# A change to a kernel

A Trainium2 kernel in raw Bass. Each change is traced through the code before it is run; then its result is given, and at the end why.

## The inputs

From the reference program:

~~~python
kernel_name = 'mk_adaln_attn_ffn_d1_seqx_r4_2db937'
~~~

The reference program's inputs, by name, type and shape:

~~~text
x: float32 [32, 64, 1024]
cond_128: float32 [32, 128]
fside_S_0: float32 [64]
L0_cond_W0: float32 [128, 128]
L0_cond_b0: float32 [128]
L0_cond_W1: float32 [128, 128]
L0_cond_b1: float32 [128]
L0_cond_W2: float32 [128, 8]
L0_cond_b2: float32 [8]
L0_cond_weight: float32 [8, 64, 64, 1]
L0_cond_bias_k: float32 [8, 64]
L0_attn_w_attn: float32 [3072, 1024]
L0_attn_w_proj: float32 [1024, 1024]
L0_attn_adapter_wte: float32 [10, 1024]
L0_attn_gating: float32 [1]
L0_cond2_weight: float32 [64, 16, 9]
L0_cond2_c_weight: float32 [64, 128]
L0_ffn_W_base: float32 [1024, 1024]
L0_ffn_b_base: float32 [1024]
L0_ffn_W_router: float32 [8, 1024]
L0_ffn_A: float32 [8, 16, 1024]
L0_ffn_B: float32 [8, 1024, 16]
~~~

## The kernel

This version passes the check below. Parts that the changes do not touch are left out, as marked.

~~~python
from contextlib import ExitStack
import numpy as np
import concourse.bass as bass
from concourse import mybir
F32 = mybir.dt.float32
F32R = mybir.dt.float32r
U32 = mybir.dt.uint32
ALU = mybir.AluOpType
ACT = mybir.ActivationFunctionType
AX = mybir.AxisListType.X
ds = bass.ds
P = 128
NB, NC, L = 32, 64, 1024
TOK = NB * NC
HD = 32
GH = P // HD
NG = L // P
UT = 512
NU = TOK // UT
UB = UT // NC
UP = UB // 2
KC = L // P
NP = NB // 2
NA = 10
NE, RANK = 8, 16
NM = 8
OB = NC * NM // P
TAPS, CG = 9, 16
PH = 8
CONV = NC // CG
NF = L + NE * RANK + NE
SCALE = 1.0 / float(np.sqrt(HD))
ASCALE = 1.0 / float(np.sqrt(L))
LORA_SCALE = 32 / RANK
HALF_SWAP = [(i + HD // 2) % HD for i in range(HD)]
Q_, K_, V_ = 0, 1, 2
MLP_COLS = (NB, P, 1, P, 1, NM, NC)
MIX_COLS = (OB * NC, OB, P // NM)
DMA_RING = 1024
def wait(eng, sem, value):
    if not isinstance(value, int) or value > 0:
        eng.wait_ge(sem, value)
def split_passes(hi_l, lo_l, hi_r, lo_r):
    return ((hi_l, hi_r), (hi_l, lo_r), (lo_l, hi_r))
class Space:
    def __init__(self, nc, prefix, at):
        self.nc, self.prefix, self.at = nc, prefix, at
    def take(self, name, shape, dt=F32):
        t = self.nc.alloc_sbuf_tensor_at(f"{self.prefix}_{name}", shape, dt, offset=self.at)
        self.at += -(-int(np.prod(shape[1:])) * 4 // 32) * 32
        return t
def split_columns(t, widths):
    ends = np.cumsum(widths)
    return [t[:, int(e - w):int(e)] for w, e in zip(widths, ends)]
def mixing(nc, ctx, d, psum, z, z_f, ctx_dram, first_weights, at):
    wst, whi, wlo, whi_f, w_in, w_hi, w_lo = first_weights
    NX = UP
    DC = 3
    bank = [psum[:, 512 * i:512 * (i + 1)] for i in range(8)]
    sb = Space(nc, "m", at).take
    def sem(name):
        return ctx.enter_context(nc.semaphore(name))
# ... lines 63 to 106 left out
    NCONST = 4
    zbank = [bank[6 - 2 * j:8 - 2 * j] for j in range(NX)]
    agg_psum, aggb_psum = bank[2:4], bank[0:2]
    def turns(eng, turn, between=None):
        turn(0)
        if between:
            between()
        for it in range(1, NP // NX):
            turn(it)
# ... lines 116 to 133 left out
    def tensor(pe):
        pe.wait_ge(mlp_in, 16)
        pe.matmul(bank[0][:, 0:NB], w0, condT, start=True, stop=True).then_inc(mlp_mm, 1)
        pe.matmul(bank[1][0:NB, 2 * NB:2 * NB + NC], condT, cwT, start=True, stop=True).then_inc(ctx_mm, 1)
        pe.wait_ge(mlp_act, 1)
        pe.matmul(bank[0][:, 64:64 + NB], w1, h0[:], start=True, stop=True).then_inc(mlp_mm, 1)
        pe.wait_ge(mlp_act, 2)
        pe.wait_ge(consts, 16 * NCONST)
        pe.wait_ge(ones_set, 1)
        pe.matmul(bank[0][0:NB, 128:128 + NM], h1[:], w2, start=True, stop=False)
        pe.matmul(bank[0][0:NB, 128:128 + NM], ones[0:1, 0:NB], b2[:], start=False, stop=True).then_inc(mlp_mm, 1)
        pe.wait_ge(soft, 5)
        pe.matmul(bank[1][:, 0:NB], att_wide[:].rearrange("b o k -> b (o k)"), ident[:], start=True, stop=True
                  ).then_inc(att_turned, 1)
        pe.wait_ge(att_spread, 1)
        for n in range(OB):
# ... lines 150 to 153 left out
            if n % 2:
                mm.then_inc(agg_mm, 1)
        pe.wait_ge(bias_wide, 1)
        for n in range(OB):
            wait(pe, aggb_copied[n % 2], n // 2)
            pe.matmul(aggb_psum[n % 2][:], biask_wide[:, n, :], att_sel[:].rearrange("p b o i -> p (b o i)"),
                      start=True, stop=True).then_inc(aggb_mm, 1)
        pe.wait_ge(agg_copied, 4)
        def turn(it):
            for j in range(NX):
# ... lines 164 to 168 left out
                for c in range(KC):
                    mm = pe.matmul(zbank[j][c // 4][:, (c % 4) * P:(c % 4 + 1) * P],
                                   xbuf[j][:, c * P:(c + 1) * P],
                                   aggT[:, ds(it * NX + j, 1), :, :].rearrange("p a b o -> p (a b o)"),
                                   start=True, stop=True)
                mm.then_inc(z_mm[j], 1)
        turns(pe, turn)
    def z_place(z, it, j, part, c0, c1):
        return z[:, ds(it, 1), part, c0:c1, j * P:(j + 1) * P].rearrange("p a c t -> p (a c) t")
    def agg_copy(copy, q, b):
        return copy(aggT[NC * b:NC * (b + 1), :, b, 32 * q:32 * q + 32].rearrange("p b o -> p o b"),
                    agg_psum[q][NC * b:NC * (b + 1), :].rearrange("p (o b) -> p o b", b=NP))
    def bias_copy(copy, n):
        o = P // NM
        return copy(aggb[:].rearrange("p (i b o) -> p b o i", b=2, o=NC)[:, :, n * o:(n + 1) * o, :],
                    aggb_psum[n % 2][:].rearrange("p (b o i) -> p b o i", b=2, i=NP))
    def scalar(act):
# ... lines 186 to 192 left out
        for b in range(2):
            agg_copy(lambda o, i: act.activation(o, i, ACT.Copy), 0, b).then_inc(agg_copied, 1)
        for n in range(1, OB, 2):
            act.wait_ge(aggb_mm, n + 1)
            bias_copy(lambda o, i: act.activation(o, i, ACT.Copy), n).then_inc(aggb_copied[1], 1)
        def split_weights():
            act.wait_ge(w_in, 16)
            for x in (K_, Q_, V_):
                act.activation(whi[:, :, x, :], wst[:, :, x, :], ACT.Copy).then_inc(w_hi[x], 1)
        def turn(it):
            for j in range(NX):
                act.wait_ge(z_sum[j], it + 1)
                act.activation(z_place(z, it, j, 0, 0, KC), zt[j][:], ACT.Copy).then_inc(z_hi[j], 1)
        turns(act, turn, split_weights)
    def z_lo(eng, it, j, c0, c1):
        return eng.tensor_tensor(z_place(z, it, j, 1, c0, c1), zt[j][:, c0:c1, :], z_place(z_f, it, j, 0, c0, c1),
                                 ALU.subtract)
    def gpsimd(pool):
        pool.memset(aggT[:], 0.0).then_inc(cleared, 1)
        def turn(it):
            for j in range(NX):
                pool.wait_ge(z_hi[j], it + 1)
                z_lo(pool, it, j, DC, KC).then_inc(z_lo_pool[j], 1)
        turns(pool, turn)
    def vector(dve):
# ... lines 218 to 221 left out
        dve.wait_ge(ctx_mm, 1)
        dve.tensor_tensor(ctx_bias[:], bank[1][0:NB, 2 * NB:2 * NB + NC], fside[:], ALU.add).then_inc(ctx_set, 1)
        dve.wait_ge(mlp_mm, 3)
        dve.reduce_max(stat[:, 0:1], bank[0][0:NB, 128:128 + NM], AX).then_inc(soft, 1)
# ... lines 226 to 249 left out
        def split_weights(names):
            for x in names:
                dve.wait_ge(w_hi[x], 1)
                dve.tensor_tensor(wlo[:, :, x, :], wst[:, :, x, :], whi_f[:, :, x, :], ALU.subtract
                                  ).then_inc(w_lo[x], 1)
        def make_lo(it, j):
            dve.wait_ge(z_hi[j], it + 1)
            z_lo(dve, it, j, 0, DC).then_inc(z_lo_dve[j], 1)
# ... lines 258 to 277 left out
def program(nc, d, psum, z, zbase, y_dram, x1_dram, ctx_dram, weights, out):
    wst, whi, wlo, whi_f, w_in, w_hi, w_lo = weights
    bank = [psum[:, 512 * i:512 * (i + 1)] for i in range(8)]
    with ExitStack() as ctx:
        def sem(name):
            return ctx.enter_context(nc.semaphore(name))
        Z = 2 * KC * UT * 4
# ... lines 285 to 306 left out
        both = Space(nc, "", adapters.at)
# ... lines 308 to 325 left out
        vbd = sb("vbd", [P, UP, 2, 2, 2 * HD])
        prob = [sb(f"prob{t}", [P, 8, NC]) for t in range(2)]
        pT = [sb(f"pT{t}", [P, UP, P]) for t in range(2)]
# ... lines 329 to 342 left out
        ysb = sb("ysb", [P, UT])
# ... lines 344 to 363 left out
        NST = 3
        wf_raw = [raw0[:], raw1[:], raw2[:]]
        PL = 5
        WF_DVE = (2, 5, 7)
        bS, bPT, bY, bAD, bQ, bK, bV = bank[0:2], bank[2], bank[3], bank[4], bank[5], bank[6], bank[7]
        AKT, AVS = 2 * P, 3 * P
        AR = GH * NA
        bF, bC, bP, bT = psum[:, 0:3 * 512], psum[:, 3 * 512:5 * 512], psum[:, 5 * 512:7 * 512], psum[:, 7 * 512:8 * 512]
        CW = 388
        cuts = [(512 * i, CW * i, min(CW * (i + 1), NF)) for i in range(3)]
        HID = 512 * 2 + L - 2 * CW
# ... lines 375 to 379 left out
        turned = {Q_: sem("a_q_turned"), K_: sem("a_k_turned")}
        rotated = {Q_: sem("a_q_rotated"), K_: sem("a_k_rotated")}
        rot_step = sem("a_rot_step")
        kbd_set = sem("a_kbd_set")
# ... lines 384 to 401 left out
        ainv = sem("a_ainv")
        agated = sem("a_agated")
        aprobs = sem("a_aprobs")
        a_tr = sem("a_a_tr")
        aT_copied = sem("a_aT_copied")
        akv_mm = sem("a_akv_mm")
        akv_copied = sem("a_akv_copied")
        avs_set = sem("a_avs_set")
        avh_set = sem("a_avh_set")
        aweighted = sem("a_aweighted")
        aprob_hi = sem("a_aprob_hi")
        ak_tr = sem("a_ak_tr")
        akbd_set = sem("a_akbd_set")
        avbd_set = sem("a_avbd_set")
        y_mm = sem("a_y_mm")
        y_copied = sem("a_y_copied")
        y_out = sem("a_y_out")
        NCONST, NCLEAR, NFCONST = 10, 5, 3
        fconsts = sem("f_consts")
        edges = sem("f_edges")
        wp_in = sem("f_wp_in")
        wp_hi = sem("f_wp_hi")
        wp_lo_pool = sem("f_wp_lo_pool")
        wp_lo_dve = sem("f_wp_lo_dve")
        wf_in = [sem(f"f_wf_in{i}") for i in range(NST)]
        wf_hi_set = sem("f_wf_hi")
        wf_lo_pool = sem("f_wf_lo_pool")
        wf_lo_dve = sem("f_wf_lo_dve")
        ctxb_in = sem("f_ctxb_in")
        y_in = sem("f_y_in")
        y_hi = sem("f_y_hi")
# ... lines 433 to 460 left out
            nc, ctx, d, psum, z, z[:, :, :, :, :].bitcast(F32), ctx_dram, weights, adapters_at)
        mix_sync, mix_gpsimd, mix_tensor, mix_scalar, mix_vector = parts
        def wait_z(eng, units):
            eng.wait_ge(z_lo_pool[UP - 1], units)
            eng.wait_ge(z_lo_dve[UP - 1], units)
        block = ctx.enter_context(nc.Block())
        def first(g, u):
            return isinstance(g, int) and g == 0 and u == 0
        def last(g):
            return isinstance(g, int) and g == NG - 1
        def refill(g, u):
            return u == NU - 1 and not last(g)
        def wf_lo_count(i):
            made = [k for k in range(i + 1) if (k in WF_DVE) == (i in WF_DVE)]
            return (wf_lo_dve if i in WF_DVE else wf_lo_pool), len(made)
        @block.sync
        def _(sp):
            mix_sync(sp)
            wait_z(sp, NU)
            for dst, src in ((wte, "wteT"), (cosT, "cos"), (sinT, "sin"), (mask, "mask"), (ident, "ident"),
                             (gate, "gate"), (asel, "asel"), (amask, "amask"), (afold, "afold"), (alow, "alow")):
                sp.dma_start(dst[:], d[src]).then_inc(consts, 16)
            for dst, src in ((iota, "iota"), (loraB, "loraB"), (toep, "toep")):
                sp.dma_start(dst[:], d[src]).then_inc(fconsts, 16)
            def store_y(g, u):
                sp.wait_ge(y_copied, NU * g + u + 1)
                sp.dma_start(y_dram[u * UP:(u + 1) * UP, :, ds(g, 1), :].rearrange("i p a t -> p i (a t)"),
                             ysb[:].rearrange("p (i t) -> p i t", i=UP)).then_inc(y_out, 16)
            def load_wf(i):
                if i >= NST:
                    sp.wait_ge(*wf_lo_count(i - NST))
                sp.dma_start(wf_raw[i % NST], d["wffnT"][i]).then_inc(wf_in[i % NST], 16)
            def load_y(p):
                wait(sp, y_lo, p)
                sp.dma_start(yst[:], y_dram[ds(p, 1)].rearrange("a p k t -> p (a k) t")).then_inc(y_in, 16)
            def load_x(p):
                wait(sp, x1_set, p)
                sp.dma_start(xt[:], d["x"][ds(p * 2, 2)].rearrange("b c l -> (b c) l")).then_inc(x_in, 16)
            def early(u):
                if u == 1:
                    sp.wait_ge(mm_done[V_], NU * (NG - 1) + 1)
                    for c in range(KC):
                        sp.dma_start(wp_raw[:, c, :], d["wprojT"][c]).then_inc(wp_in, 16)
                if u == NU - 1:
                    sp.wait_ge(wp_lo_pool, PL)
                    sp.wait_ge(y_out, 16 * (NU * (NG - 1) + 1))
                    load_y(0)
                    load_x(0)
                    sp.wait_ge(wp_lo_dve, KC - PL)
                    load_wf(0)
            def unit_step(g, u):
                if last(g):
                    early(u)
                if not first(g, u):
                    store_y(*((g, u - 1) if u else (g - 1, NU - 1)))
                if u == 2 and not last(g):
                    for x in (Q_, K_, V_):
                        sp.wait_ge(w_lo[x], g + 1)
                    sp.dma_start(wst[:], d["wqkvT"][ds(g + 1, 1)].rearrange("a p k x c -> p (a k) x c")
                                 ).then_inc(w_in, 16)
            def put_aside(p):
                sp.wait_ge(x1_set, p + 1)
                sp.dma_start(x1_dram[ds(p, 1)].rearrange("a t l -> (a t) l"), x1[:]).then_inc(x1_out, 16)
            def spread(p):
                sp.wait_ge(x1_out, 16 * (p + 1))
                wait(sp, conv_mm, 2 * p)
                for f in range(PH):
                    q, u = (f - TAPS // 2) % PH, int(f < TAPS // 2)
                    sp.dma_start(x8[CG * f:CG * (f + 1), :, u:u + L // PH],
                                 x1_dram[ds(p, 1)].rearrange("a (g c) (q m) -> (a c) g q m", c=CG, q=PH)[:, :, q, :]
                                 ).then_inc(x8_in, 16)
            def store_out(p):
                sp.wait_ge(out_set, p + 1)
                sp.dma_start(out[ds(p * 2, 2)].rearrange("b c l -> (b c) l"), osb[:]).then_inc(stored, 16)
            for n in range(NG * NU):
                unit_step(n // NU, n % NU)
            sp.wait_ge(scores, 2 * NG * NU)
            sp.wait_ge(ascores, NG * NU)
            for i in range(1, NST + 1):
                load_wf(i)
# ... lines 541 to 550 left out
            load_x(1)
            sp.wait_ge(y_out, 16 * NG * NU)
            sp.dma_start(bbase[:], d["bbase"]).then_inc(bbase_in, 16)
            load_y(2)
            put_aside(1)
            spread(1)
            def pair_step(p, ahead):
                if ahead >= 2:
                    load_x(p + 2)
                if ahead >= 3:
                    load_y(p + 3)
                store_out(p)
                if ahead >= 2:
                    put_aside(p + 2)
                    spread(p + 2)
# ... lines 566 to 569 left out
        def _(pool):
            mix_gpsimd(pool)
            wait_z(pool, NU)
            for t in (kbd, vbd, akbd):
                pool.memset(t[:], 0.0).then_inc(cleared, 1)
            for t in (wte2, aprob):
                pool.memset(t[:].bitcast(F32), 0.0).then_inc(cleared, 1)
            pool.wait_ge(mm_done[V_], NU * NG - 1)
            for c in range(PL):
                pool.wait_ge(wp_hi, c + 1)
                pool.tensor_tensor(wplo[:, c, :], wp_raw[:, c, :], wphi[:, c, :].bitcast(F32), ALU.subtract
                                   ).then_inc(wp_lo_pool, 1)
            for i in range(KC):
                if i not in WF_DVE:
                    pool.wait_ge(wf_hi_set, i + 1)
                    pool.tensor_tensor(wflo[:, i, :], wf_raw[i % NST], wfhi[:, i, :].bitcast(F32), ALU.subtract
                                       ).then_inc(wf_lo_pool, 1)
            pool.wait_ge(fconsts, 16 * NFCONST)
            def add_bias(p):
                pool.wait_ge(x1_set, p + 1)
                wait(pool, out_set, p)
                pool.tensor_tensor(x1b[:].rearrange("p (m q) -> p q m", q=PH), x1[:].rearrange("p (q m) -> p q m", q=PH),
                                   bbase[:].rearrange("p (m q) -> p q m", q=PH), ALU.add).then_inc(x1b_set, 1)
            def pair_step(p, ahead):
                if ahead >= 1:
                    add_bias(p + 1)
            pool.wait_ge(wf_lo_pool, KC - len(WF_DVE))
            pool.wait_ge(bbase_in, 16)
            add_bias(0)
            for p in range(NP):
                pair_step(p, min(3, NP - 1 - p))
        @block.tensor
        def _(pe):
            mix_tensor(pe)
            def attend_scores(m, groups):
                pe.wait_ge(rotated[Q_], m + 1)
                pe.wait_ge(kbd_set, m + 1)
                wait(pe, aT_copied, m)
                wait(pe, pT_copied, 2 * m)
                wait(pe, ashifted, m)
                pe.wait_ge(akbd_set, groups)
                pe.wait_ge(avs_set, groups)
                for i in range(UP):
                    for b in range(2):
                        mm = pe.matmul(bAD[NC * b:NC * (b + 1), i * GH * NA:(i + 1) * GH * NA],
                                       qr[:, (2 * i + b) * NC:(2 * i + b + 1) * NC],
                                       akbd[:].rearrange("p h a -> p (h a)"), start=True, stop=True)
                mm.then_inc(ascores, 1)
                for s in range(UP):
                    for b in range(2):
                        for t in range(2):
                            heads = slice(2 * HD * t, 2 * HD * (t + 1))
                            mm = pe.matmul(bS[t][NC * b:NC * b + NC, s * 2 * NC:(s + 1) * 2 * NC],
                                           qr[heads, (2 * s + b) * NC:(2 * s + b + 1) * NC],
                                           kbd[heads, 2 * s + b, :, :].rearrange("p h k -> p (h k)"),
                                           start=True, stop=True)
                            if s == UP - 1 and b == 1:
                                mm.then_inc(scores, 1)
            def attend_transposes(m):
                pe.wait_ge(aprobs, m + 1)
                for i in range(UP):
                    tr = pe.transpose(bS[0][:, i * P:(i + 1) * P], aprob[:, i, :].bitcast(F32),
                                      ident[:])
                tr.then_inc(a_tr, 1)
                wait(pe, pT_copied, 2 * m)
                for t, dst in ((0, bPT), (1, bS[1])):
                    pe.wait_ge(probs, 2 * m + t + 1)
                    for j in range(4):
                        tr = pe.transpose(dst[:, j * P:(j + 1) * P],
                                          prob[t][:, 2 * j:2 * j + 2, :].rearrange("p h k -> p (h k)"), ident[:])
                    tr.then_inc(p_tr, 1)
            def attend_values(m, groups):
                pe.wait_ge(aT_copied, m + 1)
                pe.wait_ge(avbd_set, groups)
                wait(pe, y_copied, m)
                pe.matmul(bY[:], avbd[:], aT[:], start=True, stop=True)
                pe.wait_ge(vbd_set, m + 1)
                pe.wait_ge(pT_copied, 2 * m + 2)
                for s in range(UP):
                    for b in range(2):
                        for hp in range(2):
                            mm = pe.matmul(bY[2 * HD * hp:2 * HD * (hp + 1), (2 * s + b) * NC:(2 * s + b + 1) * NC],
                                           vbd[:, s, b, hp, :], pT[hp][:, s, NC * b:NC * b + NC],
                                           start=False, stop=True, skip_group_check=True)
                mm.then_inc(y_mm, 1)
            def turn_adapter(g):
                pe.wait_ge(akv_copied, g + 1)
                pe.matmul(bAD[:, AVS:AVS + P], asel[:], akv[:, P:2 * P], start=True, stop=True)
                pe.matmul(bAD[:, AKT:AKT + NA], akv[:, 0:P], afold[:], start=True, stop=True).then_inc(ak_tr, 1)
            def project_qkv(x, dst, g, u):
                pe.wait_ge(w_lo[x], g + 1)
                for c in range(KC):
                    if x == V_ and u == 0 and c == KC // 2:
                        turn_adapter(g)
                    for i, (w, zs) in enumerate(split_passes(whi, wlo, z[:, u, 0, c, :], z[:, u, 1, c, :])):
                        mm = pe.matmul(dst, w[:, c, x, :], zs,
                                       start=(c == 0 and i == 0), stop=(c == KC - 1 and i == 2))
                mm.then_inc(mm_done[x], 1)
            def turn_values(m):
                pe.wait_ge(vT_copied, m + 1)
                for i in range(UP):
                    tr = pe.transpose(bV[:, i * P:(i + 1) * P], vT[:, i * P:(i + 1) * P], ident[:])
                tr.then_inc(v_tr, 1)
            def project_adapter(g, n):
                pe.wait_ge(wte_lo, 1)
                pe.wait_ge(w_lo[V_], g + 1)
                wait(pe, ashifted, n)
                for c in range(KC):
                    for i, w in enumerate((whi, wlo)):
                        mm = pe.matmul(bAD[:, 0:2 * P], wte2[:, c * 2 * NA:c * 2 * NA + P],
                                       w[:, c, K_:V_ + 1, :].rearrange("p x c -> p (x c)"),
                                       start=(c == 0 and i == 0), stop=(c == KC - 1 and i == 1))
                mm.then_inc(akv_mm, 1)
            def unit_step(g, u):
                n = NU * g + u
                groups = g + 1 if u else g
                att = not first(g, u)
                if isinstance(g, int) and g == 0:
                    wait_z(pe, u + 1 if u == 0 else NU)
                if not att:
                    for j in range(2):
                        pe.wait_ge(z_sum[j], NP // UP)
                if att:
                    attend_scores(n - 1, groups)
                    turn_values(n - 1)
                wait(pe, turned[K_], n)
                project_qkv(K_, bK, g, u)
                wait(pe, turned[Q_], n)
                project_qkv(Q_, bQ, g, u)
                if u == 0:
                    project_adapter(g, n)
                if att:
                    attend_transposes(n - 1)
                wait(pe, vbd_set, n)
                project_qkv(V_, bV, g, u)
                if att:
                    attend_values(n - 1, groups)
            def project_out(p, c0, c1):
                if c0 == 0:
                    pe.wait_ge(y_lo, p + 1)
                    wait(pe, x1_set, p)
                for c in range(c0, c1):
                    for i, (y, w) in enumerate(split_passes(yhi, ylo, wphi, wplo)):
                        for n in range(2):
                            mm = pe.matmul(bP[:, n * 512:(n + 1) * 512], y[:, c, :], w[:, c, n * 512:(n + 1) * 512],
                                           start=(c == 0 and i == 0), stop=(c == KC - 1 and i == 2))
                if c1 == KC:
                    mm.then_inc(proj_mm, 1)
            def convolve(p):
                pe.wait_ge(x8_in, 16 * PH * (p + 1))
                wait(pe, conv_set, 2 * p)
                for b in range(2):
                    for g in range(CONV):
                        for j in range(2):
                            o = 512 * b + P * g
                            mm = pe.matmul(bC[:, o:o + P], x8[:, CONV * b + g, j:j + P], toep[:, g, j, :],
                                           start=(j == 0), stop=(j == 1))
                    mm.then_inc(conv_mm, 1)
            def last_layer(p, columns, c):
                if isinstance(p, int) and p == 0:
                    pe.wait_ge(*wf_lo_count(c))
                if c == 0:
                    pe.wait_ge(c_lo, 2 * (p + 1))
                for i, (a, w) in enumerate(split_passes(chi, clo, wfhi, wflo)):
                    for k in columns:
                        if c == 0 and i == 0:
                            wait(pe, bank_free[k], p)
                        at, n0, n1 = cuts[k]
                        mm = pe.matmul(bF[:, at:at + n1 - n0], a[:, c, :], w[:, c, n0:n1],
                                       start=(c == 0 and i == 0), stop=(c == KC - 1 and i == 2))
                        if c == KC - 1 and i == 2 and k == 2:
                            mm.then_inc(hidden_mm, 1)
                        if c == KC - 1 and i == 2 and k == 1:
                            mm.then_inc(ffn_mm, 1)
            def turn_hidden(p):
                pe.wait_ge(hw_set, p + 1)
                wait(pe, hwT_set, p)
                pe.transpose(bT[:, 0:P], hw[:], ident[:]).then_inc(hw_tr, 1)
            def low_rank(p):
                if isinstance(p, int) and p == 0:
                    pe.wait_ge(lora_lo, 1)
                pe.wait_ge(hwT_set, p + 1)
                for k in (2, 0, 1):
                    at, n0, n1 = cuts[k]
                    n1 = min(n1, L)
                    for h, w in split_passes(hwThi, hwTlo, loraBhi, loraBlo):
                        mm = pe.matmul(bF[:, at:at + n1 - n0], h[:], w[:, n0:n1],
                                       start=False, stop=True, skip_group_check=True)
                    if k != 0:
                        mm.then_inc(lora_mm, 1)
            for n in range(NG * NU):
                unit_step(n // NU, n % NU)
            m = NG * NU - 1
            attend_scores(m, NG)
            turn_values(m)
            pe.wait_ge(turned[Q_], NG * NU)
            pe.wait_ge(turned[K_], NG * NU)
            pe.wait_ge(wp_lo_pool, PL)
            pe.wait_ge(wp_lo_dve, KC - PL)
            project_out(0, 0, KC)
            attend_transposes(m)
            attend_values(m, NG)
            project_out(1, 0, 6)
            pe.wait_ge(fconsts, 16 * NFCONST)
            pe.wait_ge(y_copied, NG * NU)
            pe.wait_ge(ashifted, NG * NU)
            pe.wait_ge(edges, 2)
            convolve(0)
            project_out(1, 6, KC)
            def pair_step(p, ahead):
                if ahead >= 2:
                    for c in range(KC):
                        last_layer(p, (2, 0, 1), c)
# ... lines 783 to 787 left out
                    project_out(p + 2, 5, KC)
                    return
                for k in (2, 0, 1):
                    if k == 1:
# ... lines 792 to 797 left out
            for p in range(NP):
                pair_step(p, min(3, NP - 1 - p))
        @block.scalar
        def _(act):
            mix_scalar(act)
            act.wait_ge(consts, 16 * NCONST)
            act.wait_ge(cleared, NCLEAR)
            act.activation(wte2_parts[:, :, 0, :], wte[:], ACT.Copy).then_inc(wte_hi, 1)
            def split_hi(x, g, n):
                act.wait_ge(w_in, 16 * g + 16)
                wait(act, mm_done[x], n)
                if x != Q_:
                    wait(act, akv_mm, g)
                act.activation(whi[:, :, x, :], wst[:, :, x, :], ACT.Copy).then_inc(w_hi[x], 1)
            def attend_exp(m):
                for t in range(2):
                    act.wait_ge(shifted, 2 * m + t + 1)
                    act.activation(prob[t][:], prob[t][:], ACT.Exp, scale=SCALE).then_inc(exped, 1)
                act.wait_ge(ashifted, m + 1)
                act.activation(atmp[:], atmp[:], ACT.Exp, scale=ASCALE).then_inc(aexped, 1)
            def attend_copies(m):
                act.wait_ge(a_tr, m + 1)
                wait(act, y_mm, m)
                act.activation(aT[:], bS[0][:], ACT.Copy).then_inc(aT_copied, 1)
                for t, src in ((0, bPT), (1, bS[1])):
                    act.wait_ge(p_tr, 2 * m + t + 1)
                    act.activation(pT[t][:].rearrange("p s q -> p (s q)"), src[:], ACT.Copy).then_inc(pT_copied, 1)
            def y_copy(m):
                act.wait_ge(y_mm, m + 1)
                wait(act, y_out, 16 * m)
                act.activation(ysb[:], bY[:], ACT.Copy).then_inc(y_copied, 1)
            def wproj_hi(c0, c1):
                for c in range(c0, c1):
                    act.wait_ge(mm_done[V_], NU * (NG - 1) + 2)
                    act.wait_ge(wp_in, 16 * KC)
                    act.activation(wphi[:, c, :], wp_raw[:, c, :], ACT.Copy).then_inc(wp_hi, 1)
            def wffn_hi(i0, i1):
                for i in range(i0, i1):
                    act.wait_ge(mm_done[V_], NU * NG)
                    act.wait_ge(wf_in[i % NST], 16 * (i // NST + 1))
                    act.activation(wfhi[:, i, :], wf_raw[i % NST], ACT.Copy).then_inc(wf_hi_set, 1)
            def split_y(p):
                act.wait_ge(y_in, 16 * (p + 1))
                wait(act, proj_mm, p)
                act.activation(yhi[:], yst[:], ACT.Copy).then_inc(y_hi, 1)
            def split_conv(p):
                wait(act, ffn_mm, p)
                for b in range(2):
                    act.wait_ge(conv_set, 2 * p + b + 1)
                    act.activation(chi[:, :, NC * b:NC * (b + 1)], ct[:, :, NC * b:NC * (b + 1)], ACT.Copy
                                   ).then_inc(c_hi, 1)
            def route_and_copy(p):
                act.wait_ge(route, ROUTE_EXP + ROUTE_ALL * p)
                act.activation(rs[:, 1:2], rs[:, 0:1], ACT.Exp).then_inc(route_exp, 1)
                act.wait_ge(hw_tr, p + 1)
                wait(act, lora_mm, 2 * p)
                act.activation(hwThi[:], bT[:, 0:P], ACT.Copy).then_inc(hwT_hi, 1)
            def unit_step(g, u):
                n = NU * g + u
                att = not first(g, u)
                if att:
                    attend_exp(n - 1)
                act.wait_ge(rotated[K_], n + 1)
                wait(act, scores, 2 * n)
                for h in range(GH):
                    cp = act.activation(kbd[HD * h:HD * (h + 1), :, h % 2, :],
                                        kr[HD * h:HD * (h + 1), :].rearrange("p (b k) -> p b k", k=NC), ACT.Copy)
                cp.then_inc(kbd_set, 1)
                if refill(g, u):
                    split_hi(K_, g + 1, n + 1)
                if u == 0:
                    act.wait_ge(akv_mm, g + 1)
                    wait(act, ak_tr, g)
                    act.activation(akv[:], bAD[0:2 * NA, 0:2 * P], ACT.Copy).then_inc(akv_copied, 1)
                if att:
                    attend_copies(n - 1)
                if last(g) and u == 2:
                    wproj_hi(0, 4)
                if last(g) and u == NU - 1:
                    split_y(0)
                if refill(g, u):
                    split_hi(Q_, g + 1, n + 1)
                if u == 0:
                    act.wait_ge(ak_tr, g + 1)
                    wait(act, ascores, n)
                    for h in range(GH):
                        cp = act.activation(akbd[HD * h:HD * (h + 1), h, :], bAD[HD * h:HD * (h + 1), AKT:AKT + NA],
                                            ACT.Copy)
                    cp.then_inc(akbd_set, 1)
                act.wait_ge(mm_done[V_], n + 1)
                wait(act, v_tr, n)
                act.activation(vT[:], bV[:], ACT.Copy).then_inc(vT_copied, 1)
                if refill(g, u):
                    split_hi(V_, g + 1, n + 1)
                if att:
                    y_copy(n - 1)
                act.wait_ge(v_tr, n + 1)
                wait(act, y_mm, n)
                for b in range(2):
                    for h in range(2):
                        cp = act.activation(
                            vbd[NC * h:NC * (h + 1), :, b, :, HD * h:HD * (h + 1)],
                            bV[NC * b:NC * (b + 1), :].rearrange("p (s a h e) -> p s a h e", s=UP, a=2, h=2)[:, :, :, h, :],
                            ACT.Copy)
                cp.then_inc(vbd_set, 1)
                if last(g) and u == 2:
                    wproj_hi(4, KC)
            for n in range(NG * NU):
                unit_step(n // NU, n % NU)
            wffn_hi(0, 1)
            m = NG * NU - 1
            attend_exp(m)
            wffn_hi(1, 4)
# ... lines 911 to 913 left out
            wffn_hi(4, KC - 1)
            act.wait_ge(y_out, 16 * NG * NU)
            act.wait_ge(fconsts, 16 * NFCONST)
            act.activation(loraBhi[:], loraB[:], ACT.Copy).then_inc(lora_hi, 1)
            wffn_hi(KC - 1, KC)
            split_conv(0)
            def pair_step(p, ahead):
                if ahead >= 2:
                    split_y(p + 2)
                route_and_copy(p)
                if ahead >= 1:
                    split_conv(p + 1)
            for p in range(NP):
                pair_step(p, min(3, NP - 1 - p))
        @block.vector
        def _(dve):
# ... lines 930 to 936 left out
            def split_lo(x, g, n):
                dve.wait_ge(w_hi[x], g + 1)
                wait(dve, mm_done[x], n)
                if x != Q_:
                    wait(dve, akv_mm, g)
                dve.tensor_tensor(wlo[:, :, x, :], wst[:, :, x, :], whi_f[:, :, x, :], ALU.subtract
                                  ).then_inc(w_lo[x], 1)
            def rotate(x, src, dst, n, used, count):
                tab = [t[:].rearrange("p (a k) -> p a k", a=1).broadcast_to([P, UB, NC]) for t in (cosT, sinT)]
                i = 0 if x == K_ else 2
                dve.wait_ge(mm_done[x], n + 1)
                wait(dve, rotated[Q_ if x == K_ else K_], n if x == K_ else n + 1)
                for s, c in used:
                    wait(dve, s, c)
                dve.tensor_tensor(dst[:].rearrange("p (b k) -> p b k", k=NC),
                                  src[:].rearrange("p (b k) -> p b k", k=NC), tab[0], ALU.mult).then_inc(rot_step, 1)
                dve.stream_shuffle(rot[:], src[:], HALF_SWAP).then_inc(turned[x], 1)
                dve.wait_ge(turned[x], n + 1)
                r = rot[:].rearrange("p (b k) -> p b k", k=NC)
                dve.tensor_tensor(r, r, tab[1], ALU.mult).then_inc(rot_step, 1)
                dve.wait_ge(rot_step, 4 * n + i + 2)
                dve.tensor_tensor(dst[:], dst[:], rot[:], ALU.add).then_inc(rotated[x], 1)
            def attend_softmax(m):
                maskb = mask[:].rearrange("p (a k) -> p a k", a=1).broadcast_to([P, 8, NC])
                def spread(t, k):
                    return stat[:, t, k, :].rearrange("p (a b) -> p a b", b=1).broadcast_to([P, 8, NC])
                def aspread(k):
                    return astat[:, k, :].rearrange("p (a b) -> p a b", b=1).broadcast_to([P, UP * GH, NA])
                for t in range(2):
                    dve.wait_ge(scores, 2 * m + t + 1)
                    wait(dve, p_tr, 2 * m)
                    dve.tensor_tensor(prob[t][:], bS[t][:].rearrange("p (a k) -> p a k", k=NC), maskb, ALU.add
                                      ).then_inc(masked, 1)
                    dve.wait_ge(masked, 2 * m + t + 1)
                    dve.tensor_reduce(stat[:, t, 0, :], prob[t][:], AX, ALU.max).then_inc(row_max, 1)
                    dve.wait_ge(row_max, 2 * m + t + 1)
                    dve.tensor_tensor(prob[t][:], prob[t][:], spread(t, 0), ALU.subtract).then_inc(shifted, 1)
                dve.wait_ge(ascores, m + 1)
                asrc = bAD[:, 0:UP * GH * NA].rearrange("p (a k) -> p a k", k=NA)
                dve.tensor_reduce(astat[:, 0, :], asrc, AX, ALU.max).then_inc(amax, 1)
                dve.wait_ge(amax, m + 1)
                wait(dve, aprobs, m)
                dve.tensor_tensor(atmp[:], asrc, aspread(0), ALU.subtract).then_inc(ashifted, 1)
                for t in range(2):
                    dve.wait_ge(exped, 2 * m + t + 1)
                    dve.tensor_reduce(stat[:, t, 1, :], prob[t][:], AX, ALU.add).then_inc(row_sum, 1)
                    dve.wait_ge(row_sum, 2 * m + t + 1)
                    dve.reciprocal(stat[:, t, 2, :], stat[:, t, 1, :]).then_inc(inverted, 1)
                    dve.wait_ge(inverted, 2 * m + t + 1)
                    dve.tensor_tensor(prob[t][:], prob[t][:], spread(t, 2), ALU.mult).then_inc(probs, 1)
                dve.wait_ge(aexped, m + 1)
                dve.tensor_reduce(astat[:, 1, :], atmp[:], AX, ALU.add).then_inc(asum, 1)
                dve.wait_ge(asum, m + 1)
                dve.reciprocal(astat[:, 2, :], astat[:, 1, :]).then_inc(ainv, 1)
                dve.wait_ge(ainv, m + 1)
                dve.tensor_scalar(astat[:, 2, :], astat[:, 2, :], gate[:, 0:1], None, ALU.mult).then_inc(agated, 1)
                dve.wait_ge(agated, m + 1)
                wait(dve, a_tr, m)
                dve.tensor_tensor(atmp[:], atmp[:], aspread(2), ALU.mult).then_inc(aweighted, 1)
                dve.wait_ge(aweighted, m + 1)
                parts = aprob[:, :, 0:3 * AR].rearrange("p i (c k) -> p i c k", c=3)
                flat = atmp[:].rearrange("p (i h) a -> p i (h a)", i=UP)
                dve.tensor_copy(parts[:, :, 0:3:2, :],
                                flat.rearrange("p i (c k) -> p i c k", c=1).broadcast_to([P, UP, 2, AR])
                                ).then_inc(aprob_hi, 1)
                dve.wait_ge(aprob_hi, m + 1)
                dve.tensor_tensor(aprob[:, :, AR:2 * AR], flat, aprob[:, :, 0:AR].bitcast(F32), ALU.subtract
                                  ).then_inc(aprobs, 1)
            def wproj_lo(c0, c1):
                for c in range(c0, c1):
                    dve.wait_ge(mm_done[V_], NU * NG - 1)
                    dve.wait_ge(wp_hi, c + 1)
                    dve.tensor_tensor(wplo[:, c, :], wp_raw[:, c, :], wphi[:, c, :].bitcast(F32), ALU.subtract
                                      ).then_inc(wp_lo_dve, 1)
            def wffn_lo(i):
                dve.wait_ge(wf_hi_set, i + 1)
                dve.tensor_tensor(wflo[:, i, :], wf_raw[i % NST], wfhi[:, i, :].bitcast(F32), ALU.subtract
                                  ).then_inc(wf_lo_dve, 1)
            def split_y(p):
                dve.wait_ge(y_hi, p + 1)
                wait(dve, proj_mm, p)
                dve.tensor_tensor(ylo[:], yst[:], yhi[:].bitcast(F32), ALU.subtract).then_inc(y_lo, 1)
            def residual(p):
                dve.wait_ge(proj_mm, p + 1)
                dve.wait_ge(x_in, 16 * (p + 1))
                wait(dve, x1b_set, p)
                wait(dve, x1_out, 16 * p)
                dve.tensor_tensor(x1[:].rearrange("p (q m) -> p m q", q=PH), bP.rearrange("p (m q) -> p m q", q=PH),
                                  xt[:].rearrange("p (m q) -> p m q", q=PH), ALU.add).then_inc(x1_set, 1)
            def convolved(p):
                wait(dve, c_lo, 2 * p)
                wait(dve, ffn_mm, p)
                for b in range(2):
                    tokens = slice(NC * b, NC * (b + 1))
                    dve.wait_ge(conv_mm, 2 * p + b + 1)
                    dve.tensor_tensor(
                        ct[:, :, tokens].rearrange("p q (g o) -> p g q o", g=CONV),
                        bC[:, 512 * b:512 * (b + 1)].rearrange("p (g q o) -> p g q o", g=CONV, q=PH),
                        ctxb[:, ds(p * P + b * NC, NC)].rearrange("p (g a o) -> p g a o", g=CONV, a=1)
                        .broadcast_to([P, CONV, PH, CG]), ALU.add).then_inc(conv_set, 1)
                    dve.wait_ge(c_hi, 2 * p + b + 1)
                    dve.tensor_tensor(clo[:, :, tokens], ct[:, :, tokens], chi[:, :, tokens].bitcast(F32), ALU.subtract
                                      ).then_inc(c_lo, 1)
            def router(p):
                base = ROUTE_ALL * p
                count = [0]
                def then(ins):
                    ins.then_inc(route, 1)
                    count[0] += 1
                    dve.wait_ge(route, base + count[0])
# ... lines 1047 to 1055 left out
                dve.wait_ge(route_exp, p + 1)
                then(dve.tensor_scalar(rs[:, 2:3], rs[:, 1:2], 1.0, None, ALU.add))
                then(dve.reciprocal(rs[:, 3:4], rs[:, 2:3]))
                then(dve.tensor_scalar(rs[:, 6:7], rs[:, 3:4], LORA_SCALE, None, ALU.mult))
                then(dve.tensor_tensor(rs[:, 7:8], rs[:, 1:2], rs[:, 6:7], ALU.mult))
                for k in range(2):
                    then(dve.tensor_scalar(we[:, k, :], iota[:], rs[:, 4 + k:5 + k], rs[:, 6 + k:7 + k],
                                           ALU.is_equal, ALU.mult))
                then(dve.tensor_tensor(we[:, 2, :], we[:, 0, :], we[:, 1, :], ALU.add))
                assert count[0] == ROUTE_ALL
                wait(dve, hw_tr, p)
# ... lines 1067 to 1069 left out
                                  ALU.mult).then_inc(hw_set, 1)
                dve.wait_ge(hwT_hi, p + 1)
                wait(dve, lora_mm, 2 * p)
                dve.tensor_tensor(hwTlo[:], bT[:, 0:P], hwThi[:].bitcast(F32), ALU.subtract).then_inc(hwT_set, 1)
            def finish(p):
                dve.wait_ge(lora_mm, 2 * p + 1)
                dve.wait_ge(x1b_set, p + 1)
                wait(dve, stored, 16 * p)
                dve.tensor_tensor(osb[:, 2 * CW:L], bF[:, 1024:HID], x1b[:, 2 * CW:L], ALU.add).then_inc(hidden_free, 1)
                dve.wait_ge(lora_mm, 2 * p + 2)
                dve.tensor_tensor(osb[:, 0:2 * CW].rearrange("p (a c) -> p a c", a=2),
                                  bF[:, 0:1024].rearrange("p (a c) -> p a c", a=2)[:, :, 0:CW],
                                  x1b[:, 0:2 * CW].rearrange("p (a c) -> p a c", a=2), ALU.add).then_inc(out_set, 1)
            def unit_step(g, u):
                n = NU * g + u
                if not first(g, u):
                    attend_softmax(n - 1)
                rotate(K_, bK, kr, n, ((kbd_set, n),), n)
                if last(g) and u == NU - 1:
                    wproj_lo(PL, KC - 1)
                rotate(Q_, bQ, qr, n, ((scores, 2 * n), (ascores, n)), n)
                if refill(g, u):
                    split_lo(K_, g + 1, n + 1)
                    split_lo(Q_, g + 1, n + 1)
                    split_lo(V_, g + 1, n + 1)
                if u == 0:
                    dve.wait_ge(akbd_set, g + 1)
                    wait(dve, avbd_set, g)
                    dve.tensor_tensor(avs[:], bAD[:, AVS:AVS + P], amask[:], ALU.mult).then_inc(avs_set, 1)
                    dve.wait_ge(avs_set, g + 1)
                    dve.tensor_scalar(avh[:], avs[:], alow[:, 0:1], None, ALU.mult).then_inc(avh_set, 1)
                    dve.wait_ge(avh_set, g + 1)
                    wait(dve, y_mm, n)
                    dve.tensor_tensor(avbd[:], avs[:], avh[:].bitcast(F32), ALU.subtract).then_inc(avbd_set, 1)
                if last(g) and u == NU - 1:
                    wproj_lo(KC - 1, KC)
                    split_y(0)
            for n in range(NG * NU):
                unit_step(n // NU, n % NU)
            attend_softmax(NG * NU - 1)
            wffn_lo(WF_DVE[0])
            residual(0)
            split_y(1)
            wffn_lo(WF_DVE[1])
            dve.wait_ge(fconsts, 16 * NFCONST)
            dve.wait_ge(ctxb_in, 16)
            dve.wait_ge(wp_lo_dve, KC - PL)
            convolved(0)
            wffn_lo(WF_DVE[2])
            residual(1)
            dve.wait_ge(y_out, 16 * NG * NU)
            dve.wait_ge(lora_hi, 1)
            dve.tensor_tensor(loraBlo[:], loraB[:], loraBhi[:].bitcast(F32), ALU.subtract).then_inc(lora_lo, 1)
            def pair_step(p, ahead):
                if ahead >= 2:
                    split_y(p + 2)
                router(p)
                if ahead >= 2:
                    finish(p)
                if ahead >= 1:
                    convolved(p + 1)
                if ahead < 2:
                    finish(p)
                if ahead >= 2:
                    residual(p + 2)
            for p in range(NP):
                pair_step(p, min(3, NP - 1 - p))
ROUTE_EXP, ROUTE_ALL = 3, 12
def build(nc, d, out):
    y_dram = nc.dram_tensor("y_scratch", (NP, P, NG, P), F32).ap()
    ctx_dram = nc.dram_tensor("ctx_scratch", (1, TOK), F32).ap()
    x1_dram = nc.dram_tensor("x1_scratch", (NP, P, L), F32).ap()
    with ExitStack() as ctx:
        psum = ctx.enter_context(nc.psum_tensor("psum", [P, 8 * 512], F32))
        zbase = -(-nc.sbuf_base // 32) * 32
        z = ctx.enter_context(nc.sbuf_tensor("z", [P, NU, 2, KC, UT], F32R))
        wst = ctx.enter_context(nc.sbuf_tensor("w_st", [P, KC, 3, P], F32))
        whi = ctx.enter_context(nc.sbuf_tensor("w_hi", [P, KC, 3, P], F32R))
        wlo = ctx.enter_context(nc.sbuf_tensor("w_lo", [P, KC, 3, P], F32R))
        w_in = ctx.enter_context(nc.semaphore("w_in"))
        w_his = {x: ctx.enter_context(nc.semaphore(f"w_hi_set{x}")) for x in (Q_, K_, V_)}
        w_los = {x: ctx.enter_context(nc.semaphore(f"w_lo_set{x}")) for x in (Q_, K_, V_)}
        weights = (wst, whi, wlo, whi[:, :, :, :].bitcast(F32), w_in, w_his, w_los)
        program(nc, d, psum, z, zbase, y_dram, x1_dram, ctx_dram, weights, out)
def constants():
# ... lines 1155 to 1160 left out
    return {
        "asel": ((row[None, :] % NA == np.arange(2 * NA)[:, None] % NA) & (part < 3)[None, :]).astype(np.float32),
        "afold": np.tile(np.eye(NA, dtype=np.float32), (2, 1)),
        "alow": (part == 2)[:, None].astype(np.float32),
        "amask": ((row[:, None] // NA == np.arange(P)[None, :] // HD) & (part < 3)[:, None]).astype(np.float32),
        "cos": np.tile(np.concatenate([cos, cos], 0), (GH, 1)),
        "sin": np.tile(np.concatenate([-sin, sin], 0), (GH, 1)),
        "mask": np.where(k <= q, 0.0, -1e30).astype(np.float32),
        "ident": np.eye(P, dtype=np.float32),
        "iota": np.tile(np.arange(NE, dtype=np.float32), (P, 1)),
# ... lines 1171 to 1201 left out
def kernel(**inputs):
# ... lines 1203 to 1206 left out
    for name, a in {**layouts({k: np.asarray(a) for k, a in inputs.items()}), **constants()}.items():
        a = np.ascontiguousarray(a)
        arrays[f"in_{name}"] = a
        d[name] = nc.dram_tensor(f"in_{name}", a.shape, mybir.dt.from_np(a.dtype), kind="ExternalInput").ap()
    out = nc.dram_tensor("out_0", (NB, NC, L), F32, kind="ExternalOutput").ap()
# ... lines 1212 to 1215 left out
~~~

## The check

Each version is built for the chip and then run in the instruction-level simulator with its race detector on. The run must end, and the outputs must be finite and agree with the reference within bounds. A version can fail by a data race, a semaphore race, a deadlock, NaN or inf, wrong values, a read of memory that it has not written, or a refusal by the build. The simulator fills memory that was never written with NaN and refuses most reads of bytes that still belong to an earlier tile. The race detector takes semaphore waits and drains, with what follows from them, as order. Queue order serves between TensorE's matmuls and transposes, except in the row-tile case below; on another engine it does not order a compute instruction's write after an earlier compute instruction's read, whatever the distance. It also counts as data races, when nothing orders them, two engines on one PSUM bank and 32-partition quadrant, reads included; two matmuls from different row tiles of one tiling mode into one bank and quadrant; and two Pool instructions in which different Q7 cores both read or both write the same 16 partitions, the cores being counted from each operand's start partition. A wait on an engine's compute instruction covers its earlier compute instructions. Most reads of SBUF or PSUM bytes last written under another tensor's name are refused, padding included.

## Change 1, to the kernel above

~~~diff
--- before.py
+++ after.py
@@ -414,6 +414,7 @@
         akbd_set = sem("a_akbd_set")
         avbd_set = sem("a_avbd_set")
         y_mm = sem("a_y_mm")
+        y_even = sem("a_y_even")
         y_copied = sem("a_y_copied")
         y_out = sem("a_y_out")
         NCONST, NCLEAR, NFCONST = 10, 5, 3
@@ -645,13 +646,17 @@
                 pe.matmul(bY[:], avbd[:], aT[:], start=True, stop=True)
                 pe.wait_ge(vbd_set, m + 1)
                 pe.wait_ge(pT_copied, 2 * m + 2)
+                pe.wait_ge(turned[K_], min(m + 2, NG * NU))
                 for s in range(UP):
                     for b in range(2):
                         for hp in range(2):
-                            mm = pe.matmul(bY[2 * HD * hp:2 * HD * (hp + 1), (2 * s + b) * NC:(2 * s + b + 1) * NC],
-                                           vbd[:, s, b, hp, :], pT[hp][:, s, NC * b:NC * b + NC],
-                                           start=False, stop=True, skip_group_check=True)
-                mm.then_inc(y_mm, 1)
+                            for h, dst in enumerate((bY, bK)):
+                                rows = slice(NC * h, NC * (h + 1))
+                                mm = pe.matmul(dst[2 * HD * hp:2 * HD * (hp + 1), (2 * s + b) * NC:(2 * s + b + 1) * NC],
+                                               vbd[rows, s, b, hp, :], pT[hp][rows, s, NC * b:NC * b + NC],
+                                               start=(h == 1), stop=True, skip_group_check=True)
+                                if s == UP - 1 and b == 1 and hp == 1:
+                                    mm.then_inc(y_mm, 1)
             def turn_adapter(g):
                 pe.wait_ge(akv_copied, g + 1)
                 pe.matmul(bAD[:, AVS:AVS + P], asel[:], akv[:, P:2 * P], start=True, stop=True)
@@ -693,6 +698,7 @@
                     attend_scores(n - 1, groups)
                     turn_values(n - 1)
                 wait(pe, turned[K_], n)
+                wait(pe, y_copied, n - 1)
                 project_qkv(K_, bK, g, u)
                 wait(pe, turned[Q_], n)
                 project_qkv(Q_, bQ, g, u)
@@ -817,15 +823,15 @@
                 act.activation(atmp[:], atmp[:], ACT.Exp, scale=ASCALE).then_inc(aexped, 1)
             def attend_copies(m):
                 act.wait_ge(a_tr, m + 1)
-                wait(act, y_mm, m)
+                wait(act, y_mm, 2 * m)
                 act.activation(aT[:], bS[0][:], ACT.Copy).then_inc(aT_copied, 1)
                 for t, src in ((0, bPT), (1, bS[1])):
                     act.wait_ge(p_tr, 2 * m + t + 1)
                     act.activation(pT[t][:].rearrange("p s q -> p (s q)"), src[:], ACT.Copy).then_inc(pT_copied, 1)
             def y_copy(m):
-                act.wait_ge(y_mm, m + 1)
+                act.wait_ge(y_mm, 2 * m + 2)
                 wait(act, y_out, 16 * m)
-                act.activation(ysb[:], bY[:], ACT.Copy).then_inc(y_copied, 1)
+                act.activation(ysb[:], bY[:], ACT.Copy).then_inc(y_even, 1)
             def wproj_hi(c0, c1):
                 for c in range(c0, c1):
                     act.wait_ge(mm_done[V_], NU * (NG - 1) + 2)
@@ -892,7 +898,7 @@
                 if att:
                     y_copy(n - 1)
                 act.wait_ge(v_tr, n + 1)
-                wait(act, y_mm, n)
+                wait(act, y_mm, 2 * n)
                 for b in range(2):
                     for h in range(2):
                         cp = act.activation(
@@ -1002,6 +1008,9 @@
                 dve.wait_ge(aprob_hi, m + 1)
                 dve.tensor_tensor(aprob[:, :, AR:2 * AR], flat, aprob[:, :, 0:AR].bitcast(F32), ALU.subtract
                                   ).then_inc(aprobs, 1)
+            def add_odd_heads(m):
+                dve.wait_ge(y_even, m + 1)
+                dve.tensor_tensor(ysb[:], bK[:], ysb[:], ALU.add).then_inc(y_copied, 1)
             def wproj_lo(c0, c1):
                 for c in range(c0, c1):
                     dve.wait_ge(mm_done[V_], NU * NG - 1)
@@ -1082,6 +1091,8 @@
                                   x1b[:, 0:2 * CW].rearrange("p (a c) -> p a c", a=2), ALU.add).then_inc(out_set, 1)
             def unit_step(g, u):
                 n = NU * g + u
+                if n >= 2:
+                    add_odd_heads(n - 2)
                 if not first(g, u):
                     attend_softmax(n - 1)
                 rotate(K_, bK, kr, n, ((kbd_set, n),), n)
@@ -1099,16 +1110,18 @@
                     dve.wait_ge(avs_set, g + 1)
                     dve.tensor_scalar(avh[:], avs[:], alow[:, 0:1], None, ALU.mult).then_inc(avh_set, 1)
                     dve.wait_ge(avh_set, g + 1)
-                    wait(dve, y_mm, n)
+                    wait(dve, y_mm, 2 * n)
                     dve.tensor_tensor(avbd[:], avs[:], avh[:].bitcast(F32), ALU.subtract).then_inc(avbd_set, 1)
                 if last(g) and u == NU - 1:
                     wproj_lo(KC - 1, KC)
                     split_y(0)
             for n in range(NG * NU):
                 unit_step(n // NU, n % NU)
+            add_odd_heads(NG * NU - 2)
             attend_softmax(NG * NU - 1)
             wffn_lo(WF_DVE[0])
             residual(0)
+            add_odd_heads(NG * NU - 1)
             split_y(1)
             wffn_lo(WF_DVE[1])
             dve.wait_ge(fconsts, 16 * NFCONST)
~~~

### Trace

1. The diff, hunk by hunk.
 - New semaphore `y_even`.
 - `attend_values`: new wait on `turned[K_]`. Each 128-row matmul splits into two 64-row ones, h=0 into bY (bank 3) and h=1 into bK (bank 6). `y_mm` now rises twice per unit.
 - PE `unit_step`: `wait(pe, y_copied, n - 1)` ahead of the K projection.
 - ACT: `y_mm` counts doubled in `attend_copies`, `y_copy` and the vbd write. `y_copy` raises `y_even` instead of `y_copied`.
 - DVE: new `add_odd_heads`, ysb = bK + ysb, raising `y_copied`. It is called at unit n>=2 for n-2, after the loop for NG*NU-2, and after `residual(0)` for NG*NU-1. The avbd wait is doubled.

2. Arithmetic of the split. vbd is filled on rows `NC * h:NC * (h + 1)` at columns `HD * h:HD * (h + 1)`, and the rest is cleared by `pool.memset`. Rows 0-63 therefore give only the even head's 32 output rows, and rows 64-127 only the odd head's. The sum of both halves is the old product. The loops cover s=0..3, b=0..1 and hp=0..1, so 8 blocks of 64 columns on two 64-partition halves fill all of bK's 128 x 512 floats. Every byte that `add_odd_heads` reads has been written.

3. Flags. Could `start=True` on h=1 destroy earlier blocks? By the Trainium skill (PSUM), `first_mm` clears bits over the bank and quadrants, not data. Each block in bK is written once with no accumulation, so earlier columns keep their data. On bY, h=0 has `start=False` after `pe.matmul(bY[:], avbd[:], aT[:], start=True...)`, which set the bits of all columns, so it adds as before.

4. Row tiles. Do row tiles 0 and 64 meet in one bank and quadrant? h=0 writes only bank 3 and h=1 only bank 6. The avbd matmul uses the full array, another tiling mode. The pairs of one mode go to different banks, so nothing here collides.

5. Counts. Unit m leaves `y_mm` at 2m+2. `y_copy(0)` waits 2, `y_copy(15)` 32, `y_copy(31)` 64. `attend_copies(m)` waits 2m, vbd for unit n waits 2n, and avbd 2n; each means that unit n-1 (or m-1) has finished. All increments come from PE, in order, and the visible waits agree.

6. Steady state on bank 6. With NU=4 and NG=8 there are 32 units. In PE unit 1, `project_qkv(K_)` writes bK, then `attend_values(0)` waits `turned[K_]` >= 2. The shuffle of unit 1 raises that after the cosine multiply has also read bK, and a wait covers earlier DVE instructions. In PE unit 2, `wait(pe, y_copied, 1)` holds K's projection until `add_odd_heads(0)` has read bK. Unit 16 likewise waits 15, and unit 31 waits 30. Inside the loop bank 6 is ordered in both directions.

7. ysb. ACT writes it after `wait(act, y_out, 16 * m)`, DVE adds after `y_even` >= m+1, and SP stores after `y_copied`. The previous add precedes the previous store, so ACT's rewrite follows it. The add has one PSUM input and one SBUF input, both fp32 starting at partition 0, which is legal for VectorE.

8. Can the loop hang? DVE unit n begins with `add_odd_heads(n - 2)`, which needs `y_copy(n-2)` in ACT unit n-1, hence `attend_values(n-2)` at the end of PE unit n-1. That needs `turned[K_]` >= n, from DVE unit n-1. It also needs `y_copied` >= n-2, from the add at the start of DVE unit n-1. All lie earlier, so no cycle forms. In SP's unit 31 `early` needs only stores through 28 before `load_y(0)`, and those have been issued by then.

9. The tail, where banks get new names: `bP = psum[:, 5 * 512:7 * 512]` is banks 5 and 6, so its second half is bK. Before the change the tail's `attend_values` never touched bank 6, so `project_out(0, 0, KC)` could be placed ahead of it. Now `attend_values(30)` in unit 31 leaves odd heads in bank 6 for `add_odd_heads(30)`, and after the loop PE runs `attend_scores(31)`, `turn_values(31)`, four waits, and `project_out(0, 0, KC)`, which writes bank 6. Is that write ordered after the DVE read?

10. Waits before it: `rotated[Q_]` 32, `kbd_set` 32, `aT_copied` 31, `pT_copied` 62, `ashifted` 31, `akbd_set` 8, `avs_set` 8, `vT_copied` 32, `turned` 32, `wp_lo_pool` 5, `wp_lo_dve` 3, and `y_lo` 1. The DVE ones are raised at latest by `split_y(0)` in unit 31, which stands ahead of `add_odd_heads(NG * NU - 2)`. On ACT, the vT copy of unit 31 comes before `y_copy(30)`. No printed wait demands `y_copied` >= 31 here; unit 31's own wait demanded only 30. DVE's read of bK and PE's write of bank 6 are therefore unordered.

11. The other end of the tail. `project_out(0)` leaves its product in banks 5-6 for `residual(0)`, which reads bP on DVE. PE goes on to `attend_transposes(31)` and `attend_values(31)`, whose h=1 matmuls overwrite bank 6. Their waits are `aT_copied` 32, `avbd_set` 8, `y_copied` 31, `vbd_set` 32, `pT_copied` 64 and `turned[K_]` 32. These lead back on DVE to `attend_softmax(31)` and `add_odd_heads(30)`, which precede `wffn_lo(WF_DVE[0])` and `residual(0)`. Nothing asks for `x1_set` 1 before the overwrite. That is a second unordered pair, and the projection of the first batch pair can be replaced by head outputs.

12. Remaining tail: `project_out(1, 0, 6)` waits `y_lo` 2, and `split_y(1)` follows `add_odd_heads(31)` on DVE, so that read is safe. `add_odd_heads(31)` sits behind `residual(0)`, which needs `proj_mm` 1, raised before `attend_values(31)`; no cycle arises. Part of the ACT tail (lines 911-913) is left out, but ACT lines cannot add the missing PE waits, and the PE tail is printed in full up to there.

13. Weighing. Two conflicts on bank 6 stand: `project_out(0)` against `add_odd_heads(30)`, met first, and `attend_values(31)` against `residual(0)`. Wrong values would follow as well, but the detector reports an unordered PE write and DVE read on one bank and quadrant whatever the timing. The forecast is a data race.

Verdict before the run: it fails with a data race (chance of passing: 3 in 100).

### Result

The version failed with a data race.

~~~text
PsumBankConflict: PSUM bank conflict (core 0): PE WRITE(psum) and the earlier DVE READ(psum) both use PSUM bank 6, partitions 0-31, and nothing orders them: the earlier instruction is DVE instruction #1023 and engine PE is only synchronized with DVE instructions through #1022.
Prior Instruction I-12818 : DVE TensorTensor wait:S[a_y_even]>=31 out=[dt.float32@a_ysb_99_set:[[512, 128], [1, 512]]] in=[dt.float32@psum_set+3072:[[4096, 128], [1, 512]], dt.float32@a_ysb_99_set:[[512, 128], [1, 512]]] op=AluOpType.add  update:S[a_y_copied]++1
Current Instruction I-6477 :  PE Matmult out=[dt.float32@psum_set+3072:[[4096, 128], [1, 512]]] in=[dt.float32r@f_wphi_50_set+512:[[8192, 128], [1, 512]], dt.float32r@f_yhi_55_set:[[1024, 128], [1, 128]]] start_tensor_calc=True stop_tensor_calc=False tile_size=(128, 128) tile_position=(0, 0) 
~~~

## Trying a fix

Steps 9 and 10 found this: PE I-6477 is `project_out(0)` writing bank 6, and DVE #1023, waiting `a_y_even` 31, is `add_odd_heads(30)`. PE needs `y_copied` 31 there. Step 11's second pair needs `x1_set` 1 ahead of `attend_values(31)`.

~~~diff
--- before.py
+++ after.py
@@ -773,6 +773,8 @@
             pe.wait_ge(wp_lo_pool, PL)
             pe.wait_ge(wp_lo_dve, KC - PL)
+            pe.wait_ge(y_copied, NG * NU - 1)
             project_out(0, 0, KC)
             attend_transposes(m)
+            pe.wait_ge(x1_set, 1)
             attend_values(m, NG)
             project_out(1, 0, 6)
~~~

The first wait puts `project_out(0)` after `add_odd_heads(30)`, the second puts the last odd heads after `residual(0)`. Neither closes a cycle in the printed code: `y_copy(30)` needs work of PE unit 31 only, and `residual(0)` needs `proj_mm` 1, `x_in` 16, the softmax and, for `wffn_lo(WF_DVE[0])` ahead of it, `wf_hi_set` 3, all reachable before `attend_values(31)`. What remains is a left-out line that still counts `y_mm` by units, or an order in the left-out tail that blocks. Chance of passing: 85 in 100.

The patched version passed the check.

The pass confirms that both reads of bank 6 are now ordered and that no cycle forms; it was not run on a chip, and no run tested the second wait alone. It cures the fault. "`y_copy(30)` needs work of PE unit 31 only" is false: `wait(act, y_out, 16 * m)` also needs store 29. `attend_values(31)` gives up its overlap with `residual(0)`, its bank 3 matmuls included, though only h=1 writes bank 6.

## Why change 1 failed

The deciding rule is printed in the check: two engines on one PSUM bank and 32-partition quadrant need an order. Before the change DVE's loop read bank 6 only in `rotate`, which the `turned` waits cover, and the tail's `attend_values` never wrote it. By the Trainium skill's PSUM page a chip is at risk too: accesses at the same time collide and the read mostly returns wrong data; an early write also destroys the heads.

The trace in hindsight. The forecast was right. Steps 9 and 10 decided it: they found only 30 demanded where 31 was needed, and the message shows that pair. The second pair, `attend_values(31)` against `residual(0)`, was not reached by the failing run, and the patched version orders it, so no run shows it alone. The printed waits support it: `y_copied` 31 leads back only to DVE work before `residual(0)`, and so does `pT_copied` 64 as far as its own waits are printed. Step 12's remark on ACT lines 911-913 holds for the first pair. For the second it says too much: the call that raises `pT_copied` 64 likely stands in those unprinted lines, and a wait of ACT's ahead of it could order DVE work for PE. The result leaves the chip's timing open.

To carry over. When a change keeps results in a PSUM bank longer, check the code after the loop, where the same bank may go by another name, and recount whether each later write there waits for the last new read and each new write waits for the reads of the tail.
